# A change to a kernel

A Trainium2 kernel in Tile for eight cores. Each change is traced through the code before it is run; then its result is given, and at the end why.

## The inputs

From the reference program:

~~~python
kernel_name = 'mk_xattn_ffn_d1_seqx_r4_a4951e'
~~~

The reference program's inputs, by name, type and shape, before any split over the cores:

~~~text
x: bfloat16 [32, 112, 512]
ctx_512: bfloat16 [32, 375, 128]
L0_xattn_Wq: bfloat16 [512, 512]
L0_xattn_Wkv_expand: bfloat16 [1024, 128]
L0_xattn_Wout: bfloat16 [512, 512]
L0_ffn_gate_w: bfloat16 [8, 512]
L0_ffn_expert_fc1: bfloat16 [8, 352, 512]
L0_ffn_expert_fc2: bfloat16 [8, 352, 512]
L0_ffn_expert_proj: bfloat16 [8, 512, 352]
L0_ffn_shared_fc1: bfloat16 [1408, 512]
L0_ffn_shared_fc2: bfloat16 [1408, 512]
L0_ffn_shared_proj: bfloat16 [512, 1408]
L0_ffn_shared_gate_w: bfloat16 [1, 512]
~~~

## The kernel

This version passes the check below.

~~~python
import contextlib
import math
import concourse.bass as bass
from concourse import mybir
from concourse.libnrt import PhysicalAddress, get_dma_mask_from_physical, logical_to_physical_core_id
BF = mybir.dt.bfloat16
F32 = mybir.dt.float32
U32 = mybir.dt.uint32
ACT = mybir.ActivationFunctionType
ALU = mybir.AluOpType
AX = mybir.AxisListType
CAP = 160
FULL = 448
REST = 96
NB = 4
S = 112
D8 = ("core_a", "core_b", "hbm")
def input_shard_spec():
    return {
        "x": (D8, None, None),
        "ctx_512": (D8, None, None),
        "L0_ffn_expert_fc1": (D8, None, None),
        "L0_ffn_expert_fc2": (D8, None, None),
        "L0_ffn_expert_proj": (None, D8, None),
        "L0_ffn_shared_fc1": (D8, None),
        "L0_ffn_shared_fc2": (D8, None),
        "L0_ffn_shared_proj": (D8, None),
    }
def kernel(tc, ins, outs):
    nc = tc.nc
    x, ctx = ins["x"], ins["ctx_512"]
    Wq, Wkv, Wout = ins["L0_xattn_Wq"], ins["L0_xattn_Wkv_expand"], ins["L0_xattn_Wout"]
    gw, sgw = ins["L0_ffn_gate_w"], ins["L0_ffn_shared_gate_w"]
    ef1, ef2, ep = ins["L0_ffn_expert_fc1"], ins["L0_ffn_expert_fc2"], ins["L0_ffn_expert_proj"]
    sf1, sf2, sp = ins["L0_ffn_shared_fc1"], ins["L0_ffn_shared_fc2"], ins["L0_ffn_shared_proj"]
    out = outs[0]
    xs_d = nc.dram_tensor("xs_d", [8 * FULL, 512], BF)
    o_d = nc.dram_tensor("o_d", [8 * FULL, 512], BF)
    cnt = [0]
    def evac(o, i):
        cnt[0] += 1
        if cnt[0] % 2:
            nc.scalar.copy(o, i)
        else:
            nc.vector.tensor_copy(o, i)
    with (
        tc.sbuf_pool(name="const", bufs=1) as cp,
        tc.sbuf_pool(name="wts", bufs=1) as wp,
        tc.psum_pool(name="ps", bufs=8) as pp,
        contextlib.ExitStack() as stack,
    ):
        def mmtile(shape, dt=F32):
            return pp.tile(shape, dt, name="mm", tag="mm", bufs=8)
        evA = wp.tile([128, 8, 2, 4, 176], BF, name="evA")
        evB = wp.tile([128, 8, 2, 4, 352], BF, name="evB")
        evC = wp.tile([128, 8, 4, 3, 2, 64], BF, name="evC")
        evD = wp.tile([128, 8, 11, 64], BF, name="evD")
        evL = wp.tile([128, 2, 4, 3, 128], BF, name="evL")
        ident = cp.tile([128, 128], BF, name="ident")
        ones = cp.tile([128, 128], BF, name="ones")
        triu = cp.tile([S, S], BF, name="triu")
        iota8 = cp.tile([S, 8], F32, name="iota8")
        iotaE = cp.tile([S, 8], F32, name="iotaE")
        xsb = cp.tile([S, NB, 512], BF, name="xsb")
        gwT = cp.tile([128, 4, 9], BF, name="gwT")
        oh = cp.tile([S, NB, 2, 8], F32, name="oh")
        msel = cp.tile([S, NB, 8], BF, name="msel")
        top = cp.tile([S, NB, 8], F32, name="top")
        tix = cp.tile([S, NB, 8], U32, name="tix")
        lg = cp.tile([S, NB, 9], F32, name="lg")
        rowE = cp.tile([1, 8], BF, name="rowE")
        jk = cp.tile([S, NB, 2, 8], F32, name="jk")
        exw = cp.tile([S, NB, 8], F32, name="exw")
        es = cp.tile([S, NB, 1], F32, name="es")
        wts = cp.tile([S, NB, 2], F32, name="wts")
        sig = cp.tile([S, NB, 1], F32, name="sig")
        slot = cp.tile([S, NB, 2], U32, name="slot")
        last = cp.tile([REST, 8], F32, name="last")
        most = cp.tile([1, 1], F32, name="most")
        mostu = cp.tile([1, 1], U32, name="mostu")
        mnD = cp.tile([128, 11, 64], BF, name="mnD")
        halfc = cp.tile([S, 2], F32, name="halfc")
        nc.vector.memset(halfc[:], -0.5)
        ecst = cp.tile([S, 1, 1], F32, name="ecst")
        nc.vector.memset(ecst[:], math.e)
        nc.scalar.preload_act_table_set("natural_log_exp_and_others")
        def rstd_of(stat_in, n, pool, tag, bufs=1):
            st = pool.tile([S, n, 6], F32, name="st" + tag, bufs=bufs)
            mv = pool.tile([S, n, 2], F32, name="mv" + tag, bufs=bufs)
            rs = pool.tile([S, n, 1], F32, name="rs" + tag, bufs=bufs)
            for i in range(n):
                nc.vector.bn_stats(st[:, i, :], stat_in[i])
                nc.vector.bn_aggr(mv[:, i, :], st[:, i, :])
            nc.gpsimd.tensor_scalar_add(rs[:], mv[:, :, 1:2], 1e-5)
            nc.gpsimd.tensor_tensor(rs[:, :, 0], rs[:, :, 0], halfc[:, 0:n], ALU.pow)
            return mv, rs
        if True:
            stack2 = stack.enter_context(contextlib.ExitStack())
            ap = stack2.enter_context(tc.sbuf_pool(name="attn", bufs=1))
            ctxT = ap.tile([128, FULL], BF, name="ctxT")
            wkT = ap.tile([128, 1024], BF, name="wkT")
            woT = ap.tile([128, 4, 512], BF, name="woT")
            qT = ap.tile([128, 4, FULL], BF, name="qT")
            kT = ap.tile([128, 4, FULL], BF, name="kT")
            vv = ap.tile([S, NB, 16, 32], BF, name="vv")
            E = ap.tile([128, 16, S], BF, name="E")
            mask4 = ap.tile([S, 1, S], BF, name="mask4")
            Mt = [ap.tile([S, 128], BF, name="Mt%d" % b) for b in range(NB)]
            mp = stack.enter_context(tc.sbuf_pool(name="mid", bufs=1, side="right", reuse_waits="tile"))
            wq2 = mp.tile([128, 2, 4, 512], BF, name="wq2", tag="tx")
            xnT = mp.tile([128, 4, FULL], BF, name="xnT", tag="txn")
            rawB = mp.tile([88, 2, 4, 512], BF, name="rawB", tag="ths", padded_shape=[128, 2, 4, 616])
            wor = mp.tile([128, 4, 512], BF, name="wor", tag="two")
            sp_ = stack2.enter_context(tc.sbuf_pool(name="start", bufs=1))
            stack.enter_context(tc.manual_schedule())
            def raw(shape, name):
                return sp_.tile(shape, BF, name=name)
            wqr, wqT = wq2[:, 0], wq2[:, 1]
            ctxr = raw([S, NB, 128], "ctxr")
            wkr = raw([128, 8, 128], "wkr")
            xns = [sp_.tile([S, 512], BF, name="xn", tag="xn", bufs=4) for b in range(NB)]
            rawA = raw([88, 2, 2, 512], "rawA")
            mnA = raw([128, 2, 4, 176], "mnA")
            gr = sp_.tile([S, 512], BF, name="gr", tag="xn", bufs=4)
            rawC = raw([128, 4, 352], "rawC")
            rawD = raw([128, 4, 128], "rawD")
            rawE = raw([64, 8, 48], "rawE")
            rawF = raw([64, 3, 8, 16], "rawF")
            mnB = raw([128, 2, 4, 352], "mnB")
            mnC = raw([128, 4, 3, 2, 64], "mnC")
            xv = x[:, :, :].rearrange("b p c -> p b c")
            wqv = Wq[:, :].rearrange("(k p) c -> p k c", p=128)
            nc.sync.dma_start(out=xsb[:, 0:2], in_=xv[:, 0:2])
            nc.scalar.dma_start(out=wkr[:], in_=Wkv[:, :].rearrange("(k p) c -> p k c", p=128))
            nc.sync.dma_start(out=ctxr[:], in_=ctx[:, 0:S, :].rearrange("b p c -> p b c"))
            nc.scalar.dma_start(out=wqr[:, :, 0:256], in_=wqv[:, :, 0:256])
            nc.sync.dma_start(out=xsb[:, 2:4], in_=xv[:, 2:4])
            nc.scalar.dma_start(out=wqr[:, :, 256:512], in_=wqv[:, :, 256:512])
            nc.sync.dma_start(out=rawA[:, 0], in_=sf1[:, :].rearrange("(k p) c -> p k c", p=88))
            nc.sync.dma_start(out=rawA[:, 1], in_=sf2[:, :].rearrange("(k p) c -> p k c", p=88))
            for f, wsrc in enumerate((ef1, ef2)):
                nc.sync.dma_start(out=rawB[:, f], in_=wsrc[0, :, :].rearrange("(k p) c -> p k c", p=88))
            nc.sync.dma_start(out=wor[:], in_=Wout[:, :].rearrange("(k p) c -> p k c", p=128))
            for e2 in range(2):
                nc.sync.dma_start(out=rawC[64 * e2:64 * e2 + 64],
                                  in_=ep[:, :, :].rearrange("(a t) c f -> t c a f", t=2)[e2])
            spv = sp[:, :].rearrange("c (r f) -> c r f", r=8)
            nc.sync.dma_start(out=rawD[0:64], in_=spv[:, 0:4, 0:128])
            nc.sync.dma_start(out=rawD[64:128], in_=spv[:, 4:8, 0:128])
            nc.sync.dma_start(out=rawE[:], in_=spv[:, :, 128:176])
            nc.sync.dma_start(out=gr[0:8, :], in_=gw[:, :])
            nc.sync.dma_start(out=gr[8:9, :], in_=sgw[:, :])
            nc.vector.memset(ones[:], 1.0)
            nc.gpsimd.affine_select(out=ident[:], in_=ones[:], pattern=[[-1, 128]], compare_op=ALU.is_equal,
                                    fill=0.0, base=0, channel_multiplier=1)
            wt = mmtile([128, 512])
            for _ in range(32):
                nc.tensor.matmul(wt[:, 0:128], ones[:], ones[:], start=True, stop=True)
            nc.vector.memset(mnD[:], 0.0)
            nc.vector.memset(mask4[:], 0.0)
            nc.vector.memset(E[:], 0.0)
            nc.gpsimd.affine_select(out=mask4[:], in_=mask4[:], pattern=[[0, 1], [-1, S]], compare_op=ALU.is_ge,
                                    fill=-1e30, base=0, channel_multiplier=1)
            cc_block = contextlib.ExitStack()
            cc = cc_block.enter_context(tc.collective(replica_groups=[list(range(8))],
                                                      shared_outs=[evA[:], evB[:], evC[:], evD[:]], sems=4))
            def send(i, ev, o, m):
                cc.remote_dma_broadcast_einops(o, m, remote_sem=cc.sems[i], repeat="R p f -> S p R f")
                cc.wait_inc(cc.sems[i], 16, acquire=[ev[:]])
            def xn_n(p, mv, rs):
                for i in range(2):
                    b = 2 * p + i
                    nc.vector.tensor_scalar(xns[b][:], xsb[:, b, :], mv[:, i, 0:1], rs[:, i, :], ALU.subtract, ALU.mult)
            ln1 = rstd_of([xsb[:, 0, :], xsb[:, 1, :]], 2, sp_, "1_0")
            xn_n(0, *ln1)
            ln1 = rstd_of([xsb[:, 2, :], xsb[:, 3, :]], 2, sp_, "1_1")
            for b in range(NB):
                nc.gpsimd.tensor_copy(Mt[b][:, 0:S], mask4[:, 0, :])
            nc.gpsimd.affine_select(out=E[:], in_=E[:], pattern=[[0, 16], [-1, S]], compare_op=ALU.not_equal,
                                    fill=1.0, base=0, channel_multiplier=1)
            nc.gpsimd.affine_select(out=E[:], in_=E[:], pattern=[[-1, 16], [0, S]], compare_op=ALU.not_equal,
                                    fill=1.0, base=-S, channel_multiplier=1)
            def tr_half(src, dst, h, copy):
                t = mmtile([128, 1024], BF)
                for c2 in range(2):
                    cc_ = h * 2 + c2
                    for k in range(4):
                        o = c2 * 512 + k * 128
                        nc.tensor.transpose(t[:, o:o + 128], src[:, k, cc_ * 128:cc_ * 128 + 128], ident[:])
                copy(dst[:, 2 * h:2 * h + 2, :].rearrange("p a b -> p (a b)"), t[:])
            t = mmtile([128, 1024], BF)
            for k in range(8):
                nc.tensor.transpose(t[:, k * 128:k * 128 + 128], wkr[:, k, :], ident[:])
            nc.scalar.copy(wkT[:], t[:])
            t = mmtile([128, 1024], BF)
            for b in range(NB):
                nc.tensor.transpose(t[:, b * S:b * S + S], ctxr[:, b, :], ident[0:S, 0:S])
            nc.scalar.copy(ctxT[:], t[:, 0:448])
            tr_half(wqr, wqT, 0, nc.scalar.copy)
            tr_half(wqr, wqT, 1, nc.scalar.copy)
            for g in range(4):
                t = mmtile([128, 512])
                nc.tensor.matmul(t[:, 0:448], wkT[:, g * 128:g * 128 + 128], ctxT[:], start=True, stop=True)
                nc.vector.tensor_copy(kT[:, g, :], t[:, 0:448])
                if g == 1:
                    xn_n(1, *ln1)
            def xn_t(b):
                t = mmtile([128, 1024], BF)
                for c in range(4):
                    nc.tensor.transpose(t[:, c * S:c * S + S], xns[b][:, c * 128:c * 128 + 128], ident[0:S, 0:S])
                nc.scalar.copy(xnT[:, :, b * S:(b + 1) * S], t[:, 0:448].rearrange("p (a q) -> p a q", a=4))
            xn_t(0)
            xn_t(1)
            tA = []
            for f in range(2):
                t = mmtile([128, 1024], BF)
                for c in range(4):
                    for k in range(2):
                        o = c * 176 + k * 88
                        nc.tensor.transpose(t[:, o:o + 88], rawA[:, f, k, c * 128:c * 128 + 128], ident[0:88, 0:88])
                tA.append(t)
            def q_half(h):
                th = slice(224 * h, 224 * h + 224)
                for g2 in range(2):
                    t = mmtile([128, 512])
                    for g in range(2):
                        for c in range(4):
                            nc.tensor.matmul(t[:, 224 * g:224 * g + 224], wqT[:, c, (2 * g2 + g) * 128:(2 * g2 + g) * 128 + 128], xnT[:, c, th],
                                             start=c == 0, stop=c == 3, skip_group_check=True)
                    nc.scalar.mul(qT[:, 2 * g2:2 * g2 + 2, th], t[:, 0:448].rearrange("p (g q) -> p g q", g=2), 1.0 / (32.0 ** 0.5))
            q_half(0)
            nc.scalar.copy(mnA[:, 0].rearrange("p a b -> p (a b)"), tA[0][:, 0:704])
            nc.vector.tensor_copy(mnA[:, 1].rearrange("p a b -> p (a b)"), tA[1][:, 0:704])
            send(0, evA, evA[:].rearrange("p r a b c -> p r (a b c)"), mnA[:].rearrange("p a b c -> p (a b c)"))
            xn_t(2)
            xn_t(3)
            def fill_v(b):
                t = mmtile([S, 512])
                nc.tensor.matmul(t[:], ctxT[:, b * S:b * S + S], wkT[:, 512:1024], start=True, stop=True)
                nc.scalar.copy(vv[:, b].rearrange("p h d -> p (h d)"), t[:])
            nc.gpsimd.affine_select(out=triu[:], in_=ones[0:S, 0:S], pattern=[[1, S]], compare_op=ALU.is_gt,
                                    fill=0.0, base=0, channel_multiplier=-1)
            nc.gpsimd.iota(iota8[:], [[1, 8]], base=0, channel_multiplier=0, allow_small_or_imprecise_dtypes=True)
            nc.gpsimd.iota(iotaE[:], [[FULL, 8]], base=0, channel_multiplier=0, allow_small_or_imprecise_dtypes=True)
            nc.gpsimd.tensor_copy(rowE[:], iotaE[0:1, :])
            nc.gpsimd.tensor_copy(rawF[:].rearrange("p l r i -> p r l i"), rawE[:].rearrange("p r (l i) -> p r l i", l=3))
            for k in range(2):
                nc.sync.dma_start(
                    out=xs_d[:, :].rearrange("(e r) c -> e r c", e=8)[:, 80 * k:80 * k + 80, :].rearrange("e p c -> p e c"),
                    in_=mnD[0:80].rearrange("p a b -> p (a b)")[:, 0:512].rearrange("p (o c) -> p o c", o=1).to_broadcast([80, 8, 512]))
            def fill_b(f, h):
                def go():
                    t = mmtile([128, 1024], BF)
                    for c2 in range(2):
                        c = h * 2 + c2
                        for k in range(4):
                            o = c2 * 352 + k * 88
                            nc.tensor.transpose(t[:, o:o + 88], rawB[:, f, k, c * 128:c * 128 + 128], ident[0:88, 0:88])
                    nc.scalar.copy(mnB[:, f, 2 * h:2 * h + 2, :].rearrange("p a b -> p (a b)"), t[:, 0:704])
                    if f == 1 and h == 1:
                        send(1, evB, evB[:].rearrange("p r a b c -> p r (a b c)"), mnB[:].rearrange("p a b c -> p (a b c)"))
                return go
            def fill_c(h):
                def go():
                    t = mmtile([128, 1024], BF)
                    for a2_ in range(2):
                        a = h * 2 + a2_
                        for ch in range(3):
                            o = a2_ * 384 + ch * 128
                            b0 = (0, 128, 224)[ch]
                            nc.tensor.transpose(t[:, o:o + 128], rawC[:, a, b0:b0 + 128], ident[:])
                    (nc.scalar.copy if h else nc.vector.tensor_copy)(mnC[:, 2 * h:2 * h + 2].rearrange("p a b c d -> p (a b c d)"), t[:, 0:768])
                    if h == 1:
                        nc.scalar.mul(mnC[0:32, 2 * h:2 * h + 2, 2, :, :], mnC[0:32, 2 * h:2 * h + 2, 2, :, :], 0.0)
                    else:
                        nc.vector.memset(mnC[0:32, 2 * h:2 * h + 2, 2, :, :], 0.0)
                    if h == 1:
                        send(2, evC, evC[:].rearrange("p r a b c d -> p r (a b c d)"), mnC[:].rearrange("p a b c d -> p (a b c d)"))
                return go
            def fill_d():
                t = mmtile([128, 1024], BF)
                for j in range(4):
                    nc.tensor.transpose(t[:, j * 128:j * 128 + 128], rawD[:, j, :], ident[:])
                for l in range(3):
                    nc.tensor.transpose(t[:, 512 + l * 64:576 + l * 64], rawF[:, l].rearrange("p r i -> p (r i)"), ident[0:64, 0:64])
                tv = t[:, 0:512].rearrange("p (j h c) -> p j h c", j=4, h=2)
                nc.scalar.copy(mnD[:, 0:4, :], tv[:, :, 0, :])
                nc.scalar.copy(mnD[:, 4:8, :], tv[:, :, 1, :])
                nc.scalar.copy(mnD[:, 8:11, :], t[:, 512:704].rearrange("p (l c) -> p l c", l=3))
            def fill_g():
                t = mmtile([128, 1024], BF)
                for c in range(4):
                    nc.tensor.transpose(t[:, c * 16:c * 16 + 9], gr[0:9, c * 128:c * 128 + 128], ident[0:9, 0:9])
                nc.scalar.copy(gwT[:], t[:, 0:64].rearrange("p (c n) -> p c n", c=4)[:, :, 0:9])
            fills = [fill_b(0, 0), fill_b(0, 1), fill_b(1, 0), fill_b(1, 1),
                     lambda: tr_half(wor, woT, 0, nc.scalar.copy), lambda: tr_half(wor, woT, 1, nc.vector.tensor_copy),
                     fill_c(0), fill_c(1), fill_g, fill_d]
            def fill():
                if fills:
                    fills.pop(0)()
            a2 = stack2.enter_context(tc.sbuf_pool(name="att2", bufs=2))
            MTs, PTs, AOs, AOTs, nrm = {}, {}, {}, {}, {}
            def toks(b):
                return slice(b * S, (b + 1) * S)
            def st_a(b):
                for t2 in range(2):
                    sps = [mmtile([S, 512]) for jj in range(2)]
                    for jj in range(2):
                        nc.tensor.matmul(sps[jj][:, 0:448], ident[0:S, 0:S], mask4[:].to_broadcast([S, 4, S]),
                                         start=True, stop=False, skip_group_check=True)
                    for g in range(4):
                        for jj in range(2):
                            r = slice(32 * (2 * t2 + jj), 32 * (2 * t2 + jj) + 32)
                            nc.tensor.matmul(sps[jj][:, g * S:g * S + S], qT[r, g, toks(b)], kT[r, g, toks(b)],
                                             start=False, stop=g == 3, skip_group_check=True)
                    for jj in range(2):
                        c0 = S + 8 * t2 + 4 * jj
                        nc.vector.tensor_reduce(
                            out=Mt[b][:, c0:c0 + 4],
                            in_=sps[jj][:, 0:448].rearrange("p (g k) -> p g k", g=4),
                            axis=AX.X, op=ALU.max, negate=True)
            def st_bt(b):
                t = mmtile([128, 1024], BF)
                nc.tensor.transpose(t[:, 0:S], Mt[b][:], ident[0:S, 0:S])
                MTs[b] = a2.tile([128, S], BF, name="MT", bufs=3)
                nc.scalar.copy(MTs[b][:], t[:, 0:S])
            def st_be(b):
                PT = PTs[b] = a2.tile([S, 16, S], BF, name="PT", bufs=2)
                for t2 in range(2):
                    sps = [mmtile([S, 512]) for jj in range(2)]
                    for jj in range(2):
                        for g in range(4):
                            h = (2 * t2 + jj) * 4 + g
                            nc.tensor.matmul(sps[jj][:, g * S:g * S + S], E[:, h, :], MTs[b][:],
                                             start=g == 0, stop=False, skip_group_check=True)
                    for g in range(4):
                        for jj in range(2):
                            r = slice(32 * (2 * t2 + jj), 32 * (2 * t2 + jj) + 32)
                            nc.tensor.matmul(sps[jj][:, g * S:g * S + S], kT[r, g, toks(b)], qT[r, g, toks(b)],
                                             start=False, stop=g == 3, skip_group_check=True)
                    for jj in range(2):
                        j = 2 * t2 + jj
                        nc.scalar.activation(PT[:, 4 * j:4 * j + 4, :].rearrange("p g q -> p (g q)"),
                                             sps[jj][:, 0:448], ACT.Exp)
            def st_c(b):
                o_, d_ = mmtile([128, 4, S]), mmtile([128, 4, S])
                for w, dst in ((None, d_), (vv, o_)):
                    for g in range(4):
                        for j in range(4):
                            nc.tensor.matmul(dst[32 * j:32 * j + 32, g, :],
                                             ones[0:S, 0:32] if w is None else w[:, b, 4 * g + j, :],
                                             PTs[b][:, 4 * j + g, :], start=True, stop=True, skip_group_check=True)
                rc = a2.tile([128, 4, S], F32, name="rc", bufs=2)
                nc.scalar.activation(rc[:], d_[:], ACT.Ln)
                nc.scalar.activation(rc[:], rc[:], ACT.Exp, scale=-1.0)
                AOTs[b] = (o_, rc)
            def st_cm(b):
                o_, rc = AOTs[b]
                AOTs[b] = a2.tile([128, 4, S], BF, name="AOT", bufs=3)
                nc.vector.tensor_tensor(AOTs[b][:], o_[:], rc[:], ALU.mult)
            def st_dw(b):
                t = mmtile([S, 512])
                for g in range(4):
                    nc.tensor.matmul(t[:], AOTs[b][:, g, :], woT[:, g, :], start=g == 0, stop=g == 3)
                nrm[b] = t
            def st_dx(b):
                nc.vector.tensor_tensor(x2[:, b, :], nrm[b][:], xsb[:, b, :], ALU.add)
                mv, rs = rstd_of([x2[:, b, :]], 1, a2, "2_%d" % b, 1)
                nrm[b] = (mv, rs)
            def st_dn(b):
                mv, rs = nrm[b]
                nc.vector.tensor_scalar(xn2s[b], x2[:, b, :], mv[:, 0, 0:1], rs[:, 0, :], ALU.subtract, ALU.mult)
            def st_et(b):
                t = mmtile([128, 1024], BF)
                for c in range(4):
                    nc.tensor.transpose(t[:, c * S:c * S + S], xn2s[b][:, c * 128:c * 128 + 128], ident[0:S, 0:S])
                nc.scalar.copy(xn2T[:, :, toks(b)], t[:, 0:448].rearrange("p (a q) -> p a q", a=4))
            def st_er(b):
                t = mmtile([S, 512])
                for c in range(4):
                    nc.tensor.matmul(t[:, 0:9], xn2T[:, c, toks(b)], gwT[:, c, :], start=c == 0, stop=c == 3)
                nc.vector.max(top[:, b, :], t[:, 0:8])
                nc.vector.max_index(tix[:, b, :], top[:, b, :], t[:, 0:8])
                nc.scalar.copy(lg[:, b, :], t[:, 0:9])
                nc.vector.tensor_tensor(oh[:, b], tix[:, b, 0:2].rearrange("p (k o) -> p k o", o=1).to_broadcast([S, 2, 8]),
                                        iota8[:].rearrange("p (o e) -> p o e", o=1).to_broadcast([S, 2, 8]), ALU.is_equal)
                nc.vector.tensor_tensor(msel[:, b, :], oh[:, b, 0, :], oh[:, b, 1, :], ALU.add)
            scat = []
            ranks = {}
            def route_p(b):
                t = ranks[b] = mmtile([S, 512])
                nc.tensor.matmul(t[:, 0:8], ones[0:1, 0:S], rowE[:], start=True, stop=False)
                for bb in range(b + 1):
                    nc.tensor.matmul(t[:, 0:8], triu[:] if bb == b else ones[0:S, 0:S], msel[:, bb, :], start=False, stop=bb == b)
            def route_v(b):
                nc.vector.tensor_tensor(jk[:, b], oh[:, b], ranks[b][:, 0:8].rearrange("p (o e) -> p o e", o=1).to_broadcast([S, 2, 8]), ALU.mult)
                with nc.allow_low_precision(reason="a whole number below 4096 and seven zeros"):
                    nc.vector.tensor_reduce(out=slot[:, b, :], in_=jk[:, b], axis=AX.X, op=ALU.add)
            def route_s(b):
                for k in range(2):
                    ins_ = nc.gpsimd.indirect_dma_start(out=xs_d[:, :], out_offset=bass.IndirectOffsetOnAxis(ap=slot[:, b, k:k + 1], axis=0),
                                                        in_=xn2s[b], in_offset=None)
                    ins_ = getattr(ins_, "ins", ins_)
                    for o_ in scat:
                        tc.declare_no_dep(ins_, o_, reason="the scatters write distinct rows")
                    scat.append(ins_)
            def count():
                t = mmtile([128, 512])
                for b in range(NB):
                    nc.tensor.matmul(t[:, 0:8], ones[0:S, :], msel[:, b, :], start=b == 0, stop=b == NB - 1)
                nc.vector.tensor_reduce(out=most[:], in_=t[0:1, 0:8], axis=AX.X, op=ALU.max)
                nc.vector.tensor_copy(mostu[:], most[:])
                nc.vector.tensor_scalar(last[:], t[0:REST, 0:8], 1.0, 0.0, ALU.subtract, ALU.max)
            def left_fc():
                for f in range(2):
                    for c in range(4):
                        nc.gpsimd.tensor_copy(evL[:, f, c].rearrange("p l (r i) -> p r l i", r=8),
                                              evA[:, :, f, c, 128:176].rearrange("p r (l i) -> p r l i", l=3))
            def shared_fc(pool, j, th, later=False):
                n = th.stop - th.start
                ts = [mmtile([128, 512]) for f in range(2)]
                for f in range(2):
                    for c in range(4):
                        nc.tensor.matmul(ts[f][:, 0:n], evA[:, j, f, c, 0:128] if j < 8 else evL[:, f, c, j - 8, :], xn2T[:, c, th],
                                         start=c == 0, stop=c == 3)
                sl = pool.tile([128, 224], BF, name="sl", bufs=2)
                nc.scalar.activation(sl[:, 0:n], ts[0][:, 0:n], ACT.Silu)
                def last():
                    nc.vector.tensor_tensor(hs[:, j, th], ts[1][:, 0:n], sl[:, 0:n], ALU.mult)
                if later:
                    return last
                last()
            Q0, Q1, H0, H1 = slice(0, 112), slice(112, 224), slice(0, 224), slice(224, 448)
            def S0(n=1):
                for _ in range(n):
                    shared_fc(a2, *sh.pop(0))
            sh = [(0, Q0)] + [(j, H0) for j in range(1, 11)] + [(0, Q1)] + [(j, H1) for j in range(11)]
            st_a(0); fill(); st_a(1); q_half(1); fill_v(0); fill(); st_bt(0); fill(); fill_v(1); st_a(2); st_be(0); st_bt(1); fill_v(2); fill(); left_fc(); st_a(3); st_be(1)
            st_c(0); st_bt(2); fill(); fill_v(3); st_cm(0); st_be(2); fill(); st_c(1); st_bt(3); st_cm(1)
            x2 = mp.tile([S, NB, 512], F32, name="x2", tag="tx")
            xn2T = mp.tile([128, 4, FULL], BF, name="xn2T", tag="txn")
            hs = mp.tile([128, 11, FULL], BF, name="hs", tag="ths")
            xn2a = mp.tile([128, 4, 512], BF, name="xn2a", tag="two")
            xn2s = [xn2a[0:S, b, :] for b in range(NB)]
            st_dw(0); st_dx(0); fill(); st_be(3); fill(); st_dw(1); fill(); st_dn(0); st_dx(1); st_et(0); st_c(2); st_cm(2); st_c(3); st_er(0); s_first = shared_fc(a2, *sh.pop(0), later=True); st_cm(3); st_dn(1)
            st_dw(2); route_p(0); st_et(1); st_dw(3); route_v(0); st_dx(2); s_first(); st_er(1); route_s(0); st_dn(2); st_dx(3)
            while fills:
                fill()
            S0(); route_p(1); route_v(1); S0(); st_et(2); S0(); st_er(2); route_s(1); st_dn(3); S0(2); route_p(2); st_et(3); route_v(2); route_s(2); S0(); st_er(3); S0(2); route_p(3); route_v(3); route_s(3); count()
            nc.vector.tensor_tensor(exw[:], top[:], top[:, :, 0:1].to_broadcast([S, NB, 8]), ALU.subtract)
            S0(9)
            stack2.close()
            fp = stack.enter_context(tc.sbuf_pool(name="ffn", bufs=2, reuse_waits="tile"))
            xs_v = xs_d[:, :].rearrange("(e r) c -> e r c", e=8)
            o_v = o_d[:, :].rearrange("(e r) c -> e r c", e=8)
            xg = [fp.tile([128, 4, 512], BF, name="xg%d" % i, bufs=1) for i in range(2)]
            xl = [fp.tile([128, 512], BF, name="xl%d" % i, bufs=1) for i in range(2)]
            for i in range(2):
                nc.sync.dma_start(out=xg[i][:], in_=xs_v[4 * i:4 * i + 4, 0:128, :].rearrange("e p c -> p e c"))
                for e in range(4):
                    nc.sync.dma_start(out=xl[i][32 * e:32 * e + 32, :], in_=xs_v[4 * i + e, 128:CAP, :])
            most_r = nc.values_load(mostu[0:1, 0:1], min_val=0, max_val=FULL,
                                    skip_runtime_bounds_check_because="a count of at most 448 tokens")
            with tc.If(most_r > CAP):
                with tc.sbuf_pool(name="rest", bufs=2) as rp:
                    row = rp.tile([REST, 3], F32, name="row", bufs=1)
                    idf = rp.tile([REST, 8, 3], F32, name="idf", bufs=1)
                    idu = rp.tile([REST, 8, 3], U32, name="idu", bufs=1)
                    nc.gpsimd.iota(row[:], [[REST, 3]], base=CAP, channel_multiplier=1, allow_small_or_imprecise_dtypes=True)
                    nc.vector.tensor_tensor(idf[:], last[:].rearrange("p (e o) -> p e o", o=1).to_broadcast([REST, 8, 3]),
                                            row[:].rearrange("p (o r) -> p o r", o=1).to_broadcast([REST, 8, 3]), ALU.min)
                    nc.vector.tensor_tensor(idf[:], idf[:], iotaE[0:REST].rearrange("p (e o) -> p e o", o=1).to_broadcast([REST, 8, 3]), ALU.add)
                    nc.vector.tensor_copy(idu[:], idf[:])
                    with tc.For_i(0, 4) as a:
                        with tc.For_i(0, 2) as e2:
                            e = a * 2 + e2
                            idx = rp.tile([REST, 3], U32, name="idx")
                            nc.vector.tensor_copy(idx[:], idu[:, bass.ds(e, 1), :].rearrange("p e r -> p (e r)"))
                            xT = rp.tile([128, 4, 3 * REST], BF, name="xT")
                            for r in range(3):
                                xr = rp.tile([REST, 512], BF, name="xr")
                                nc.gpsimd.indirect_dma_start(out=xr[:], out_offset=None, in_=xs_d[:, :],
                                                             in_offset=bass.IndirectOffsetOnAxis(ap=idx[:, r:r + 1], axis=0))
                                t = mmtile([128, 1024], BF)
                                for c in range(4):
                                    nc.tensor.transpose(t[:, c * REST:c * REST + REST], xr[:, c * 128:c * 128 + 128], ident[0:REST, 0:REST])
                                nc.vector.tensor_copy(xT[:, :, r * REST:r * REST + REST],
                                                      t[:, 0:4 * REST].rearrange("p (a b) -> p a b", a=4))
                            hr = rp.tile([128, 3, 3 * REST], BF, name="hr")
                            for ch in range(3):
                                b0 = (0, 128, 224)[ch]
                                ts = [mmtile([128, 512]) for f in range(2)]
                                for f in range(2):
                                    for c in range(4):
                                        nc.tensor.matmul(ts[f][:, 0:3 * REST],
                                                         evB[:, bass.ds(e, 1), f, c, b0:b0 + 128].rearrange("p e f -> p (e f)"),
                                                         xT[:, c, :], start=c == 0, stop=c == 3)
                                sr = rp.tile([128, 3 * REST], BF, name="sr")
                                nc.scalar.activation(sr[:], ts[0][:, 0:3 * REST], ACT.Silu)
                                nc.vector.tensor_tensor(hr[:, ch, :], ts[1][:, 0:3 * REST], sr[:], ALU.mult)
                            for r in range(3):
                                t = mmtile([128, 512])
                                for ch in range(3):
                                    nc.tensor.matmul(t[0:REST, :], hr[:, ch, r * REST:r * REST + REST],
                                                     evC[:, :, bass.ds(a, 1), ch, bass.ds(e2, 1), :].rearrange("p r a t c -> p (r a t) c"),
                                                     start=ch == 0, stop=ch == 2)
                                orr = rp.tile([REST, 512], BF, name="orr")
                                nc.scalar.copy(orr[:], t[0:REST, :])
                                nc.sync.dma_start(out=o_d[bass.ds(e * FULL + (CAP + REST * r), REST), :], in_=orr[:])
            xlTs, xes, hes = {}, {}, {}
            def ex_l(i):
                xlTs[i] = fp.tile([128, 4, 128], BF, name="xlT")
                t = mmtile([128, 1024], BF)
                for c in range(4):
                    nc.tensor.transpose(t[:, c * 128:c * 128 + 128], xl[i][:, c * 128:c * 128 + 128], ident[:])
                nc.vector.tensor_copy(xlTs[i][:].rearrange("p a b -> p (a b)"), t[:, 0:512])
            def ex_x(e):
                t = mmtile([128, 1024], BF)
                for c in range(4):
                    nc.tensor.transpose(t[:, c * 128:c * 128 + 128], xg[e // 4][:, e % 4, c * 128:c * 128 + 128], ident[:])
                xe = xes[e] = fp.tile([128, 4, CAP], BF, name="xe", bufs=3)
                nc.vector.tensor_copy(xe[:, :, 0:128], t[:, 0:512].rearrange("p (a b) -> p a b", a=4))
                nc.gpsimd.tensor_copy(xe[:, :, 128:CAP], xlTs[e // 4][:, :, 32 * (e % 4):32 * (e % 4) + 32])
            def ex_f(e):
                ts = [mmtile([128, 512]) for f in range(2)]
                for f in range(2):
                    for ch in range(3):
                        b0 = (0, 128, 224)[ch]
                        for c in range(4):
                            nc.tensor.matmul(ts[f][:, ch * CAP:ch * CAP + CAP], evB[:, e, f, c, b0:b0 + 128], xes[e][:, c, :],
                                             start=c == 0, stop=c == 3, skip_group_check=True)
                sl = fp.tile([128, 3 * CAP], BF, name="sle")
                he = hes[e] = fp.tile([128, 3, CAP], BF, name="he", bufs=8)
                nc.scalar.activation(sl[:], ts[0][:, 0:3 * CAP], ACT.Silu)
                nc.vector.tensor_tensor(he[:].rearrange("p a b -> p (a b)"), ts[1][:, 0:3 * CAP], sl[:], ALU.mult)
            def ex_g(e):
                t = mmtile([128, 512])
                for ch in range(3):
                    nc.tensor.matmul(t[:], hes[e][:, ch, 0:128], evC[:, :, e // 2, ch, e % 2, :], start=ch == 0, stop=ch == 2)
                og = fp.tile([128, 512], BF, name="og", bufs=6)
                nc.scalar.copy(og[:], t[:])
                (nc.scalar if e == 7 else nc.sync).dma_start(out=o_d[e * FULL:e * FULL + 128, :], in_=og[:])
            def ex_gl(i):
                t = mmtile([128, 512])
                for ch in range(3):
                    for e4 in range(4):
                        e = 4 * i + e4
                        nc.tensor.matmul(t[32 * e4:32 * e4 + 32, :], hes[e][:, ch, 128:CAP], evC[:, :, e // 2, ch, e % 2, :],
                                         start=ch == 0, stop=ch == 2, skip_group_check=True)
                og = fp.tile([128, 512], BF, name="ogl")
                nc.vector.tensor_copy(og[:], t[:])
                for e4 in range(4):
                    nc.sync.dma_start(out=o_v[4 * i + e4, 128:CAP, :], in_=og[32 * e4:32 * e4 + 32, :])
            ex_l(0); ex_x(0); ex_x(1); ex_f(0); ex_x(2)
            send(3, evD, evD[:].rearrange("p r a b -> p r (a b)"), mnD[:].rearrange("p a b -> p (a b)"))
            cc_block.close()
            ex_f(1); ex_g(0); ex_x(3); ex_f(2); ex_g(1)
            ex_l(1); ex_x(4); ex_f(3); ex_g(2); ex_x(5); ex_f(4); ex_g(3); ex_gl(0)
            ex_x(6); ex_f(5); ex_g(4); ex_x(7); ex_f(6); ex_g(5); ex_f(7); ex_g(6); ex_gl(1); ex_g(7)
            nc.gpsimd.tensor_tensor(exw[:], ecst[:].to_broadcast([S, NB, 8]), exw[:], ALU.pow)
            nc.scalar.activation(sig[:], lg[:, :, 8:9], ACT.Tanh, scale=0.5)
            nc.vector.tensor_scalar(sig[:], sig[:], 0.5, 0.5, ALU.mult, ALU.add)
            nc.vector.tensor_reduce(out=es[:], in_=exw[:], axis=AX.X, op=ALU.add)
            nc.vector.reciprocal(es[:], es[:])
            nc.vector.tensor_tensor(wts[:], exw[:, :, 0:2], es[:].to_broadcast([S, NB, 2]), ALU.mult)
            evBf = evB[:].rearrange("p r a b c -> p (r a b c)")
            evO = [evBf[0:S, b * 4096:(b + 1) * 4096].rearrange("p (r c) -> p r c", r=8) for b in range(NB)]
            yo = fp.tile([S, NB, 512], BF, name="yo", bufs=1)
            ov = out[:, :, :].rearrange("(r b) p c -> b p r c", b=NB)
            pieces = [(0, 0, 512), (1, 0, 512), (2, 0, 512), (3, 0, 256), (3, 256, 256)]
            with tc.collective(replica_groups=[list(range(8))], shared_outs=[evB[:]], sems=len(pieces)) as cc:
                gts = [[fp.tile([S, 512], BF, name="gt%d" % k, bufs=4) for k in range(2)] for b in range(NB)]
                def gather(b):
                    for k in range(2):
                        nc.gpsimd.indirect_dma_start(out=gts[b][k][:], out_offset=None, in_=o_d[:, :],
                                                     in_offset=bass.IndirectOffsetOnAxis(ap=slot[:, b, k:k + 1], axis=0))
                def proj(b, c0=0, n=512):
                    t = mmtile([S, 512])
                    for j in range(11):
                        nc.tensor.matmul(t[:, 0:n], hs[:, j, toks(b)], evD[:, c0 // 64:(c0 + n) // 64, j, :], start=j == 0, stop=j == 10)
                    return t
                def add_k(b, k):
                    nc.vector.scalar_tensor_tensor(x2[:, b, :], gts[b][k][:], wts[:, b, k:k + 1], x2[:, b, :], ALU.mult, ALU.add)
                def final(b, t, c0=0, n=512):
                    nc.vector.scalar_tensor_tensor(yo[:, b, c0:c0 + n], t[:, c0:c0 + n] if b < 3 else t[:, 0:n], sig[:, b, :], x2[:, b, c0:c0 + n], ALU.mult, ALU.add)
                def S1(n):
                    for _ in range(n):
                        if sh:
                            shared_fc(fp, *sh.pop(0))
                def to_rank0(lo, hi):
                    for arm in tc.SwitchCoreId([mybir.EngineType.Pool, mybir.EngineType.SP], n=128):
                        rank = arm.logical % 8
                        phys = [logical_to_physical_core_id(arm.logical - rank + r, 0) for r in range(8)]
                        masks = [get_dma_mask_from_physical(phys[r], phys[0]) for r in range(8)]
                        if rank == 0:
                            if lo == 0:
                                cc.wait_entry_barrier(synchronizes=[evB[:]])
                            for i in range(lo, hi):
                                b, c0, n = pieces[i]
                                cs = slice(c0, c0 + n)
                                nc.sync.dma_start(out=ov[b][:, 0, cs], in_=yo[:, b, cs])
                                cc.wait_inc(cc.sems[i], sum(m.bit_count() for m in masks[1:]), acquire=[evO[b][:, :, cs]])
                                nc.sync.dma_start(out=ov[b][:, 1:8, cs], in_=evO[b][:, 1:8, cs])
                        else:
                            pa = PhysicalAddress.from_phys(phys[0], node_id=arm.node_id_4)
                            for i in range(lo, hi):
                                b, c0, n = pieces[i]
                                cs = slice(c0, c0 + n)
                                cc.remote_dma(evO[b][:, rank, cs], yo[:, b, cs], remote_sem=cc.sems[i], pid=pa.pnc,
                                              routing_id=pa.rid, dma_engine_mask=masks[rank])
                S1(11)
                for b in range(4):
                    gather(b)
                ts_ = [proj(b) for b in range(3)]
                for b in range(2):
                    add_k(b, 0)
                    add_k(b, 1)
                    final(b, ts_[b])
                to_rank0(0, 2)
                add_k(2, 0)
                add_k(2, 1)
                final(2, ts_[2])
                add_k(3, 0)
                add_k(3, 1)
                for b, c0, n in pieces[3:]:
                    final(b, proj(b, c0, n), c0, n)
                to_rank0(2, 5)
~~~

## The check

Each version is built for the chip and then run in the instruction-level simulator with its race detector on. The run must end, and the outputs must be finite and agree with the reference within bounds. A version can fail by a data race, a semaphore race, a deadlock, NaN or inf, wrong values, a read of memory that it has not written, or a refusal by the build. The simulator fills memory that was never written with NaN and refuses most reads of bytes that still belong to an earlier tile. Tile gives a tile its slot at its first write; tiles of one tag take their slots in the order in which the code first writes them, while other ready work may be reordered; a deadlock over slots is found when the kernel is built.

## Change 1, to the kernel above

~~~diff
--- before.py
+++ after.py
@@ -457,8 +457,7 @@
             xl = [fp.tile([128, 512], BF, name="xl%d" % i, bufs=1) for i in range(2)]
             for i in range(2):
                 nc.sync.dma_start(out=xg[i][:], in_=xs_v[4 * i:4 * i + 4, 0:128, :].rearrange("e p c -> p e c"))
-                for e in range(4):
-                    nc.sync.dma_start(out=xl[i][32 * e:32 * e + 32, :], in_=xs_v[4 * i + e, 128:CAP, :])
+                nc.sync.dma_start(out=xl[i][:].rearrange("(e p) c -> e p c", e=4), in_=xs_v[4 * i:4 * i + 4, 128:CAP, :])
             most_r = nc.values_load(mostu[0:1, 0:1], min_val=0, max_val=FULL,
                                     skip_runtime_bounds_check_because="a count of at most 448 tokens")
             with tc.If(most_r > CAP):
@@ -539,7 +538,7 @@
                     nc.tensor.matmul(t[:], hes[e][:, ch, 0:128], evC[:, :, e // 2, ch, e % 2, :], start=ch == 0, stop=ch == 2)
                 og = fp.tile([128, 512], BF, name="og", bufs=6)
                 nc.scalar.copy(og[:], t[:])
-                (nc.scalar if e == 7 else nc.sync).dma_start(out=o_d[e * FULL:e * FULL + 128, :], in_=og[:])
+                nc.sync.dma_start(out=o_d[e * FULL:e * FULL + 128, :], in_=og[:])
             def ex_gl(i):
                 t = mmtile([128, 512])
                 for ch in range(3):
@@ -549,8 +548,7 @@
                                          start=ch == 0, stop=ch == 2, skip_group_check=True)
                 og = fp.tile([128, 512], BF, name="ogl")
                 nc.vector.tensor_copy(og[:], t[:])
-                for e4 in range(4):
-                    nc.sync.dma_start(out=o_v[4 * i + e4, 128:CAP, :], in_=og[32 * e4:32 * e4 + 32, :])
+                nc.sync.dma_start(out=o_v[4 * i:4 * i + 4, 128:CAP, :], in_=og[:].rearrange("(e p) c -> e p c", e=4))
             ex_l(0); ex_x(0); ex_x(1); ex_f(0); ex_x(2)
             send(3, evD, evD[:].rearrange("p r a b -> p r (a b)"), mnD[:].rearrange("p a b -> p (a b)"))
             cc_block.close()
@@ -583,6 +581,7 @@
                     nc.vector.scalar_tensor_tensor(x2[:, b, :], gts[b][k][:], wts[:, b, k:k + 1], x2[:, b, :], ALU.mult, ALU.add)
                 def final(b, t, c0=0, n=512):
                     nc.vector.scalar_tensor_tensor(yo[:, b, c0:c0 + n], t[:, c0:c0 + n] if b < 3 else t[:, 0:n], sig[:, b, :], x2[:, b, c0:c0 + n], ALU.mult, ALU.add)
+                    nc.scalar.dma_start(out=ov[b][:, 0, c0:c0 + n], in_=yo[:, b, c0:c0 + n])
                 def S1(n):
                     for _ in range(n):
                         if sh:
@@ -598,7 +597,6 @@
                             for i in range(lo, hi):
                                 b, c0, n = pieces[i]
                                 cs = slice(c0, c0 + n)
-                                nc.sync.dma_start(out=ov[b][:, 0, cs], in_=yo[:, b, cs])
                                 cc.wait_inc(cc.sems[i], sum(m.bit_count() for m in masks[1:]), acquire=[evO[b][:, :, cs]])
                                 nc.sync.dma_start(out=ov[b][:, 1:8, cs], in_=evO[b][:, 1:8, cs])
                         else:
~~~

### Trace

1. The diff, hunk by hunk.
- Hunk 1: four loads into `xl[i][32 * e:32 * e + 32, :]` become one load into `xl[i][:].rearrange("(e p) c -> e p c", e=4)`; the source is `xs_v[4 * i:4 * i + 4, 128:CAP, :]`, shape [4, 32, 512].
- Hunk 2: the `og` store of expert 7 moves from the scalar to the sync queue.
- Hunk 3: four stores of `ogl` become one from `og[:].rearrange("(e p) c -> e p c", e=4)` into `o_v[4 * i:4 * i + 4, 128:CAP, :]`.
- Hunk 4: `final` gains a scalar-queue store of `yo[:, b, c0:c0 + n]` into `ov[b][:, 0, c0:c0 + n]`.
- Hunk 5: the rank 0 arm loses its sync-queue store of the same bytes.
No pool tag, PSUM bank, tile size or collective semaphore count changes.

2. Hunk 1, DRAM side. For i=0 the source rows are e*448+128 to e*448+159 for e=0..3; for i=1, e=4..7. Each is 32 rows of 512, as before. CAP=160 gives 32 rows, so the shapes [4, 32, 512] agree. The rows were filled by the `mnD` zeroing (80 rows twice, 0 to 159 of every expert) and by the scatters.

3. Hunk 1, SBUF side. `xl[i]` is [128, 512] BF, so a row is 512 elements. The rearranged pattern is [[32*512, 4], [512, 32], [1, 512]]: dim 0 is e in steps of 32 partitions, dim 1 is p in steps of one whole partition. Does p reach partitions 1 to 31? The Trainium skill's DMA page says that an SBUF-side pattern whose non-leading dim steps whole partitions builds and runs but mis-addresses: the partition comes from dim 0 only, and later steps run inside that partition's row. This pattern has that property. No printed shape register grants the stated exemption.

4. Trips under that rule. At e=0, p=0 the row lands in partition 0. At p=1 it lands in partition 0 at 1024 bytes past the tile's start, beyond its 1024-byte row. At p=31 it is 31744 bytes past. The last block, e=3, starts at partition 96 and does the same. Thus only partitions 0, 32, 64 and 96 of `xl[i]` receive their rows; the other 124 have no writer.

5. Who reads them? `ex_l(0)` transposes `xl[i][:, c * 128:c * 128 + 128]` over all 128 partitions, and `ex_x` copies the result into `xe[:, :, 128:CAP]`. No other line writes `xl`. So the first use reads bytes never written under that name, and the overrun lands on neighbouring allocations. Whether the simulator follows the chip or flat indexing is not printed.

6. Hunk 3 has the same form on the source. Partition 0 would be read at 1024 to 31744 bytes past the row start of `ogl`, outside the tile. Its DRAM rows are otherwise exactly those of the old four stores. This fault comes after the load's.

7. Hunk 2. `og` has bufs=6 and expert 7's tile is written by `nc.scalar.copy` before the DMA. Tile tracks that write whichever queue issues the store, and the `o_d` gathers depend on it. The queue change closes there.

8. Hunks 4 and 5. `final` runs on every rank, so ranks 1 to 7 now store to `ov[b][:, 0, ...]` as well. Is that a race? Those ranks address their own `outs[0]`, and the printed code delivers foreign data through `evO` only on rank 0. On rank 0 the new store covers r=0 and the later one `1:8`: disjoint. Pieces (3,0,256) and (3,256,256) store disjoint columns.

9. Is `yo` ready? The new line follows the `scalar_tensor_tensor` that writes the same slice, and Tile orders the pair. The remote DMA only reads `yo`, and nothing rewrites a stored slice. The removed store had no wait or increment of `cc.sems`, so `cc.wait_inc` still counts only remote senders. This closes.

10. The weighing. The queue moves and output store hold. The partition-splitting loads and stores break the stated DMA addressing rule; the `xl` load is first met, and the transposes in `ex_l(0)` then read partitions with no writer. The doubt is whether the simulator indexes the pattern flat, in which case all bytes match. Forecast: a read of unwritten or foreign bytes, ahead of NaN or wrong values downstream.

Verdict before the run: it reads memory that it has not written, or goes out of bounds (chance of passing: 42 in 100).

### Result

The version read memory that it had not written, or went out of bounds.

~~~text
concourse.bass_interp.WorkerFailure: Worker process crashed during simulation: 1 (exit code 1), 2 (exit code 1), 3 (exit code 1), 4 (exit code 1), 5 (exit code 1), 6 (exit code 1), 7 (exit code 1), 8 (exit code 1)
Worker 1 raised ValueError: xl0_1408: access pattern [[16384, 4], [1, 16384]] at element offset 0, with 2-byte elements, spans bytes [0, 32768) of each partition, counted from the tensor's first byte there, but the tensor's bytes there are [0, 1024). On trn2 a run past the end does not wrap into the next partition: it lands on whatever is allocated after the tensor in the same one. Keep the access inside the tensor, or allocate one tensor that covers the whole range
(The other workers' errors are in this exception's `raised`, and on stderr.)
~~~

## Trying a fix

Steps 3 and 4 found this in `xl0`: the step 16384 is 32 * 512, and the folded run of 16384 two-byte elements spans 32768 bytes against 1024. Separate 32-partition DMAs supply a partition-only dim 0. Step 6's `ogl` store needs the same cure.

~~~diff
--- before.py
+++ after.py
@@ -458,5 +458,6 @@
             for i in range(2):
                 nc.sync.dma_start(out=xg[i][:], in_=xs_v[4 * i:4 * i + 4, 0:128, :].rearrange("e p c -> p e c"))
-                nc.sync.dma_start(out=xl[i][:].rearrange("(e p) c -> e p c", e=4), in_=xs_v[4 * i:4 * i + 4, 128:CAP, :])
+                for e in range(4):
+                    nc.sync.dma_start(out=xl[i][32 * e:32 * e + 32, :], in_=xs_v[4 * i + e, 128:CAP, :])
             most_r = nc.values_load(mostu[0:1, 0:1], min_val=0, max_val=FULL,
                                     skip_runtime_bounds_check_because="a count of at most 448 tokens")
@@ -549,5 +550,6 @@
                 og = fp.tile([128, 512], BF, name="ogl")
                 nc.vector.tensor_copy(og[:], t[:])
-                nc.sync.dma_start(out=o_v[4 * i:4 * i + 4, 128:CAP, :], in_=og[:].rearrange("(e p) c -> e p c", e=4))
+                for e4 in range(4):
+                    nc.sync.dma_start(out=o_v[4 * i + e4, 128:CAP, :], in_=og[32 * e4:32 * e4 + 32, :])
             ex_l(0); ex_x(0); ex_x(1); ex_f(0); ex_x(2)
             send(3, evD, evD[:].rearrange("p r a b -> p r (a b)"), mnD[:].rearrange("p a b -> p (a b)"))
~~~

Each load and store now names 32 partitions in dim 0 and 512 elements inside one row, so nothing leaves `xl` or `ogl`, and all 128 partitions get their rows. The queue move and the store in `final` stay. The remaining risk is that store: it now runs on every rank, into `out` rows that only rank 0 wrote before. If each core has its own `out`, as seems likely, nothing collides, and the pieces are disjoint. Chance of passing: 86 in 100.

The patched version passed the check.

The pass confirms that block DMAs naming 32 partitions in dim 0 cure the `xl` load, and that no second fault in the queue move or in the store in `final` stops the simulator; the patched version was not run on a chip. The `ogl` hunk was not tested alone. What is given up is the merging of four DMAs into one, at both places. No other printed DMA splits an SBUF tile's partitions over two dims of its pattern.

## Why change 1 failed

The deciding rule stands in the Trainium skill's DMA page: the DMA takes an SBUF operand's partitions from dim 0, and later steps run along that same partition. The message agrees: a run past the end of the tensor's row does not wrap into the next partition. Before the change, slices such as `xl[i][32 * e:32 * e + 32, :]` kept the partitions in dim 0. The page records such a DMA as mis-addressing on trn2, so on a chip the result would be wrong too.

The trace in hindsight. The forecast was right, and step 3 decided it. Step 4's figures recount: 31 × 1024 = 31744, and 128 − 4 = 124.

The stopping point in step 10 is only partly right: "a read of unwritten or foreign bytes". The refusal concerns the bounds of the DMA that writes `xl0`; the reads by the transposes of step 5 are a consequence that no run shows. Step 5's doubt, "Whether the simulator follows the chip or flat indexing is not printed", is settled: it holds the pattern to the chip's rule.

Step 6's second fault is real by the same rule, though no run reached it alone; the patched version does not have it. Steps 7 to 9 agree with the pass, since the patched version keeps the queue move and the store in `final`.

To carry over. When several DMAs over partition blocks are merged into one, write out the SBUF side's pattern and check that partitions appear only in dim 0, except for a destination walked through a DGE shape register; a view such as `(e p) c -> e p c` of an SBUF tile runs past its row instead.
